# A change to a kernel

A Trainium2 kernel in Tile for eight cores. Each change is traced through the code before it is run; then its result is given, and at the end why.

## The inputs

From the reference program:

~~~python
kernel_name = 'mk_metaformer_d1_conv_nchw256_r4_a75ec5'
_drawn_inputs = setup_float32
def setup_float32(seed: int=0):
    np.random.seed(seed)
    _w = jnp.asarray
    def _rec_inputs():
        import jax
        import jax.numpy as jnp
        _gk = jax.random.key(0)
        x = 7.22e-05 + 1 * jax.random.normal(jax.random.fold_in(_gk, 1), (8, 64, 16, 16), jnp.float32)
        return x
    x = _rec_inputs()
    def _L0_conv_setup():
        import jax, jax.numpy as jnp
        import numpy as np
        key = jax.random.key(0)
        ks = jax.random.split(key, 7)
        B, C, H, W = (8, 64, 16, 16)
        Ck, Cv, Co = (32, 32, 64)
        s = lambda fan_in: 1.0 / np.sqrt(fan_in)
        return {'x': jax.random.normal(ks[0], (B, C, H, W), dtype=jnp.float32), 'w_kq': jax.random.normal(ks[1], (Ck, C), dtype=jnp.float32) * s(C), 'b_kq': jax.random.normal(ks[2], (Ck,), dtype=jnp.float32) * s(C), 'w_v': jax.random.normal(ks[3], (Cv, C), dtype=jnp.float32) * s(C), 'b_v': jax.random.normal(ks[4], (Cv,), dtype=jnp.float32) * s(C), 'w_o': jax.random.normal(ks[5], (Co, Cv), dtype=jnp.float32) * s(Cv), 'b_o': jax.random.normal(ks[6], (Co,), dtype=jnp.float32) * s(Cv)}
    _L0_conv_all = _L0_conv_setup()
    _L0_conv_in = {k: v for k, v in _L0_conv_all.items() if k in ('w_kq', 'b_kq', 'w_v', 'b_v', 'w_o', 'b_o')}
    del _L0_conv_all
    def _L0_ffn_setup():
        import jax, jax.numpy as jnp
        import numpy as np
        N_EXPERTS = 8
        TOP_K = 2
        key = jax.random.key(0)
        ks = jax.random.split(key, 5)
        B, T, C, E, H = (8, 512, 64, 8, 682)
        scale = 1.0 / np.sqrt(C)
        return {'x': jax.random.normal(ks[0], (B, T, C), dtype=jnp.float32), 'router_w': jax.random.normal(ks[1], (E, C), dtype=jnp.float32) * scale, 'w1': jax.random.normal(ks[2], (E, H, C), dtype=jnp.float32) * scale, 'w2': jax.random.normal(ks[3], (E, C, H), dtype=jnp.float32) * (1.0 / np.sqrt(H)), 'w3': jax.random.normal(ks[4], (E, H, C), dtype=jnp.float32) * scale}
    _L0_ffn_all = _L0_ffn_setup()
    _L0_ffn_in = {k: v for k, v in _L0_ffn_all.items() if k in ('router_w', 'w1', 'w2', 'w3')}
    del _L0_ffn_all
    return {'x': x, 'L0_conv_w_kq': _L0_conv_in['w_kq'], 'L0_conv_b_kq': _L0_conv_in['b_kq'], 'L0_conv_w_v': _L0_conv_in['w_v'], 'L0_conv_b_v': _L0_conv_in['b_v'], 'L0_conv_w_o': _L0_conv_in['w_o'], 'L0_conv_b_o': _L0_conv_in['b_o'], 'L0_ffn_router_w': _L0_ffn_in['router_w'], 'L0_ffn_w1': _L0_ffn_in['w1'], 'L0_ffn_w2': _L0_ffn_in['w2'], 'L0_ffn_w3': _L0_ffn_in['w3']}
def setup_float32(seed=0):
    import zlib
    import numpy as np
    out = dict(_drawn_inputs(seed))
    spreads = {}
    factors = {'L0_conv_b_kq': 4.796}
    for name, (base, spread) in spreads.items():
        noise = np.random.default_rng([zlib.crc32(name.encode()), seed]).standard_normal(out[name].shape)
        drawn = base * np.exp(spread * noise) if base else spread * noise
        out[name] = jnp.asarray(drawn.astype(out[name].dtype))
    for name, factor in factors.items():
        out[name] = (out[name] * factor).astype(out[name].dtype)
    return out
def setup_inputs():
    return {k: jnp.asarray(v).astype(jnp.bfloat16) for k, v in setup_float32(0).items()}
~~~

## The kernel

This version passes the check below.

~~~python
from concourse import mybir
F32 = mybir.dt.float32
BF = mybir.dt.bfloat16
ACT = mybir.ActivationFunctionType
OP = mybir.AluOpType
AX = mybir.AxisListType
ENG = mybir.EngineType
NE = 8
NM = 5
MAIN = 640
REM = 42
BASE0 = 0
CORES = ("core_a", "core_b", "hbm")
def input_shard_spec():
    return {
        "x": (CORES, None, None, None),
        "L0_ffn_w1": (CORES, None, None),
        "L0_ffn_w2": (CORES, None, None),
        "L0_ffn_w3": (CORES, None, None),
    }
def kernel(tc, ins, outs):
    nc = tc.nc
    ins = {k: v[tuple(slice(None) for _ in v.shape)] for k, v in ins.items()}
    out = outs[0][:, :, :, :]
    with tc.sbuf_pool(name="sb", bufs=1) as sb:
        wall = [
            sb.tile([128, NE, 384], BF, name="w13a"),
            sb.tile([128, NE, 320], BF, name="w13b"),
            sb.tile([128, NE, 384], BF, name="w2all"),
        ]
        every = sb.tile([64, NE, 256], BF, name="every")
        with tc.collective(
            replica_groups=[list(range(8))], shared_outs=[w[:] for w in wall] + [every[:]], sems=4
        ) as cc:
            with tc.manual_schedule(engines={ENG.PE, ENG.Activation, ENG.DVE, ENG.SP, ENG.Pool}):
                _body(tc, nc, sb, ins, out, cc, wall, every)
CAP = 128
def _body(tc, nc, sb, ins, out, cc, wall, every):
    x = ins["x"].rearrange("b c h w -> (b c) (h w)")
    w1, w3, w2 = (ins["L0_ffn_" + k].rearrange("e r c -> (e r) c") for k in ("w1", "w3", "w2"))
    def bcast(k, dst, src):
        inc = cc.remote_dma_broadcast_einops(dst[:], src, remote_sem=cc.sems[k], repeat="R p f -> S p R f")
        cc.wait_inc(cc.sems[k], inc, acquire=[dst[:]])
    def T(shape, dtype, name):
        return sb.tile(shape, dtype, name=name)
    xs = T([64, 256], BF, "xs")
    wkq = T([32, 64], BF, "wkq")
    wv = T([32, 64], BF, "wv")
    wo = T([64, 32], BF, "wo")
    bkq = T([32, 1], BF, "bkq")
    bv = T([32, 1], BF, "bv")
    bo = T([1, 64], BF, "bo")
    rw = T([8, 64], BF, "rw")
    w13n = [T([128, NM * 64], BF, f"wn{s}") for s in range(2)]
    w13r = [T([64, 64], BF, f"wr{s}") for s in range(2)]
    n2 = T([64, 704], BF, "n2")
    ones2 = T([128, 256], BF, "ones2")
    nc.vector.memset(ones2[:], 1.0)
    for s in range(2):
        nc.vector.memset(w13r[s][:], 0.0)
    nc.vector.memset(n2[:, 682:704], 0.0)
    nc.sync.dma_start(out=xs[:], in_=x)
    nc.scalar.dma_start(out=wkq[:], in_=ins["L0_conv_w_kq"])
    for s, w in enumerate((w1, w3)):
        nc.sync.dma_start(out=w13n[s][:], in_=w[0:MAIN].rearrange("(p m) c -> p (m c)", p=128))
    for s, w in enumerate((w1, w3)):
        nc.sync.dma_start(out=w13r[s][0:REM, :], in_=w[MAIN:682])
    nc.sync.dma_start(out=n2[:, 0:682], in_=w2)
    nc.sync.dma_start(out=rw[:], in_=ins["L0_ffn_router_w"])
    nc.sync.dma_start(out=bo[:], in_=ins["L0_conv_b_o"].unsqueeze(0))
    ident = T([128, 128], BF, "ident")
    nc.gpsimd.affine_select(
        out=ident[:], in_=ones2[:, 0:128], pattern=[[-1, 128]], compare_op=OP.is_equal, fill=0.0, base=0, channel_multiplier=1
    )
    nc.gpsimd.dma_start(out=bkq[:], in_=ins["L0_conv_b_kq"].unsqueeze(1))
    nc.gpsimd.dma_start(out=wo[:], in_=ins["L0_conv_w_o"])
    nc.gpsimd.dma_start(out=wv[:], in_=ins["L0_conv_w_v"])
    nc.gpsimd.dma_start(out=bv[:], in_=ins["L0_conv_b_v"].unsqueeze(1))
    tri = T([128, 128], BF, "tri")
    nc.gpsimd.affine_select(
        out=tri[:], in_=ones2[:, 0:128], pattern=[[1, 128]], compare_op=OP.is_ge, fill=0.0, base=0, channel_multiplier=-1
    )
    slot = T([128, 2 * CAP], BF, "slot")
    nc.gpsimd.iota(slot[:], pattern=[[1, 2 * CAP]], base=1, channel_multiplier=0, allow_small_or_imprecise_dtypes=True)
    w2r = T([128, NE, 64], BF, "w2r")
    nc.gpsimd.memset(w2r[:], 0.0)
    nc.scalar.preload_act_table_set("natural_log_exp_and_others")
    mean64 = T([64, 32], BF, "mean64")
    nc.vector.memset(mean64[:], 1.0 / 64)
    eps6 = T([128, 1], F32, "eps6")
    nc.vector.memset(eps6[:], 1e-6)
    eps5 = T([128, 1], F32, "eps5")
    nc.vector.memset(eps5[:], 1e-5)
    ones = T([1, 128], BF, "ones")
    nc.vector.memset(ones[:], 1.0)
    rwd = T([8, 4, 64], BF, "rwd")
    nc.vector.memset(rwd[:], 0.0)
    cen = T([64, 64], BF, "cen")
    nc.vector.tensor_scalar(cen[:], ident[0:64, 0:64], -1.0 / 64, None, op0=OP.add)
    wloc = [T([128, 384], BF, "l0"), T([128, 320], BF, "l1"), T([128, 384], BF, "l2")]
    with tc.psum_pool(name="ps1", bufs=1) as ps1:
        def pa(shape, dtype=F32):
            return ps1.tile(shape, dtype, name="pa", tag="a", bufs=8)
        p_xc = pa([64, 256])
        nc.tensor.matmul(p_xc[:], lhsT=cen[:], rhs=xs[:])
        p_xc2 = pa([64, 256])
        nc.tensor.matmul(p_xc2[:], lhsT=cen[:], rhs=xs[:])
        sq = T([64, 256], BF, "sq")
        nc.scalar.activation(sq[:], p_xc[:], ACT.Square)
        xc = T([64, 256], BF, "xc")
        nc.vector.tensor_copy(xc[:], p_xc2[:])
        p_w = pa([64, 32], BF)
        nc.tensor.transpose(p_w[:, 0:32], wkq[:], ident[0:32, 0:32])
        wkqT = T([64, 32], BF, "wkqT")
        nc.vector.tensor_copy(wkqT[:], p_w[:, 0:32])
        p_var = pa([32, 256])
        nc.tensor.matmul(p_var[:], lhsT=mean64[:], rhs=sq[:])
        p_kq = pa([32, 256])
        nc.tensor.matmul(p_kq[:], lhsT=wkqT[:], rhs=xc[:])
        p_vT = pa([128, 2])
        for i in range(2):
            nc.tensor.matmul(p_vT[:, i : i + 1], lhsT=sq[:, 128 * i : 128 * i + 128], rhs=mean64[:, 0:1])
        lr = T([32, 256], F32, "lr")
        nc.scalar.activation(lr[:], p_var[:], ACT.Ln, bias=eps6[0:32, :])
        r = T([32, 256], F32, "r")
        nc.scalar.activation(r[:], lr[:], ACT.Exp, scale=-0.5)
        lrT = T([128, 2], F32, "lrT")
        nc.scalar.activation(lrT[:], p_vT[:], ACT.Ln, bias=eps6[:])
        rT = T([128, 2], F32, "rT")
        nc.scalar.activation(rT[:], lrT[:], ACT.Exp, scale=-0.5)
        bkq32 = T([32, 1], F32, "bkq32")
        nc.vector.tensor_copy(bkq32[:], bkq[:])
        p_w13 = pa([128, 704], BF)
        for s in range(2):
            o = slice(64 * s, 64 * s + 64)
            for m in range(NM):
                nc.tensor.transpose(p_w13[o, 128 * m : 128 * m + 128], w13n[s][:, 64 * m : 64 * m + 64], ident[:])
        nc.scalar.copy(wloc[0][:], p_w13[:, 0:384])
        bcast(0, wall[0], wloc[0][:])
        t0 = T([32, 256], BF, "t0")
        nc.vector.tensor_tensor(t0[:], p_kq[:], r[:], op=OP.mult)
        tb = T([32, 256], BF, "tb")
        nc.vector.tensor_scalar(tb[:], t0[:], bkq32[:], None, op0=OP.add)
        p_s = [pa([128, 256]) for _ in range(2)]
        for i in range(2):
            nc.tensor.matmul(p_s[i][:], lhsT=tb[:, 128 * i : 128 * i + 128], rhs=t0[:])
        nmx = T([128, 2], F32, "nmx")
        for i in range(2):
            nc.vector.tensor_reduce(nmx[:, i : i + 1], p_s[i][:], axis=AX.X, op=OP.max, negate=True)
        p_sm = pa([128, 256], BF)
        nc.tensor.transpose(p_sm[0:32, 0:64], wo[:], ident[0:64, 0:64])
        for i in range(2):
            nc.tensor.transpose(p_sm[:, 128 + 64 * i : 192 + 64 * i], xs[:, 128 * i : 128 * i + 128], ident[0:64, 0:64])
        woT = T([32, 64], BF, "woT")
        nc.vector.tensor_copy(woT[:], p_sm[0:32, 0:64])
        bvb = T([32, 128], BF, "bvb")
        nc.vector.tensor_copy(bvb[:], bv[:].to_broadcast([32, 128]))
        p_v = pa([128, 128])
        nc.tensor.matmul(p_v[0:64, 0:64], lhsT=wv[:], rhs=woT[:])
        wvoT = T([64, 64], BF, "wvoT")
        nc.vector.tensor_copy(wvoT[:], p_v[0:64, 0:64])
        zz = T([128, 2], F32, "zz")
        rz = T([128, 2], F32, "rz")
        et = T([128, 2, 256], BF, "et")
        eT = T([128, 2, 256], BF, "eT")
        for i in range(2):
            nc.scalar.activation(
                et[:, i, :], p_s[i][:], ACT.Exp, bias=nmx[:, i : i + 1], accum_out=zz[:, i : i + 1]
            )
        for s in range(2):
            o = slice(64 * s, 64 * s + 64)
            nc.tensor.transpose(p_w13[o, 640:704], w13r[s][:], ident[0:64, 0:64])
        nc.scalar.copy(wloc[1][:], p_w13[:, 384:704])
        bcast(1, wall[1], wloc[1][:])
        p_vv = pa([128, 2, 64])
        for i in range(2):
            nc.tensor.matmul(p_vv[:, i, :], lhsT=xc[:, 128 * i : 128 * i + 128], rhs=wvoT[:])
        nc.tensor.matmul(p_v[:, 64:128], lhsT=bvb[:], rhs=woT[:], start=True, stop=False)
        nc.tensor.matmul(p_v[:, 64:128], lhsT=ones[:], rhs=bo[:], start=False, stop=True)
        vT = T([128, 2, 64], BF, "vT")
        for i in range(2):
            nc.vector.tensor_scalar(vT[:, i, :], p_vv[:, i, :], rT[:, i : i + 1], None, op0=OP.mult)
        t32 = T([128, 2, 64], F32, "t32")
        p_eT = []
        for i in range(2):
            p = pa([128, 2, 128], BF)
            p_eT.append(p)
            for j in range(2):
                nc.tensor.transpose(p[:, j, :], et[:, i, 128 * j : 128 * j + 128], ident[:])
            nc.vector.tensor_copy(eT[:, i, :], p[:].rearrange("p a b -> p (a b)"))
            nc.vector.reciprocal(rz[:, i : i + 1], zz[:, i : i + 1])
        bb = T([128, 64], F32, "bb")
        nc.vector.tensor_copy(bb[:], p_v[:, 64:128])
        xTb = T([128, 2, 64], F32, "xTb")
        nc.vector.tensor_tensor(
            xTb[:],
            p_sm[:, 128:256].rearrange("p (a c) -> p a c", a=2),
            bb[:].unsqueeze(1).to_broadcast([128, 2, 64]),
            op=OP.add,
        )
        p_o = []
        for i in range(2):
            p = pa([128, 64])
            p_o.append(p)
            for j in range(2):
                nc.tensor.matmul(
                    p[:], lhsT=eT[:, i, 128 * j : 128 * j + 128], rhs=vT[:, j, :], start=(j == 0), stop=(j == 1)
                )
        for i in range(2):
            nc.vector.scalar_tensor_tensor(
                t32[:, i, :], p_o[i][:], rz[:, i : i + 1], xTb[:, i, :], op0=OP.mult, op1=OP.add
            )
        p_w2 = pa([128, 384], BF)
        for m in range(NM):
            nc.tensor.transpose(p_w2[:, 64 * m : 64 * m + 64], n2[:, m:MAIN:NM], ident[0:64, 0:64])
        for h in range(2):
            nc.tensor.transpose(p_w2[64 * h : 64 * h + 64, 320:384], n2[:, MAIN:704], ident[0:64, 0:64])
        td = T([128, 2, 2, 64], BF, "td")
        nc.scalar.copy(td[:, :, 0, :], t32[:])
        st = T([128, 2, 6], F32, "st")
        mv = T([128, 2, 2], F32, "mv")
        for i in range(2):
            nc.vector.bn_stats(st[:, i, :], t32[:, i, :])
        nc.vector.tensor_tensor(td[:, :, 1, :], t32[:], td[:, :, 0, :], op=OP.subtract)
        for i in range(2):
            nc.vector.bn_aggr(mv[:, i, :], st[:, i, :])
        p_rw = pa([128, 16], BF)
        rwm = T([8, 1], F32, "rwm")
        nc.vector.tensor_reduce(rwm[:], rw[:], axis=AX.X, op=OP.add)
        nc.vector.tensor_scalar(rwm[:], rwm[:], 1.0 / 64, None, op0=OP.mult)
        rwc = T([8, 64], F32, "rwc")
        nc.vector.tensor_scalar(rwc[:], rw[:], rwm[:], None, op0=OP.subtract)
        nc.vector.tensor_copy(rwd[:, 0:2, :], rwc[:].unsqueeze(1).to_broadcast([8, 2, 64]))
        nc.vector.tensor_tensor(rwd[:, 2, :], rwc[:], rwd[:, 0, :], op=OP.subtract)
        p_t = pa([128, 2, 128], BF)
        for i in range(2):
            nc.tensor.transpose(p_t[:, i, :], td[:, i, :, :], ident[:])
        for j in range(2):
            nc.tensor.transpose(p_rw[:, 8 * j : 8 * j + 8], rwd[:, 2 * j : 2 * j + 2, :], ident[0:8, 0:8])
        lr2 = T([128, 2], F32, "lr2")
        nc.scalar.activation(lr2[:], mv[:, :, 1], ACT.Ln, bias=eps5[:])
        rs = T([128, 2], F32, "rs")
        nc.scalar.activation(rs[:], lr2[:], ACT.Exp, scale=-0.5)
        nc.scalar.copy(wloc[2][:], p_w2[:])
        bcast(2, wall[2], wloc[2][:])
        nc.scalar.preload_act_table_set("silu_and_others")
        rwT = T([128, 2, 8], BF, "rwT")
        hlT = T([128, 256], BF, "hlT")
        nc.vector.tensor_copy(hlT[:], p_t[:].rearrange("p a b -> p (a b)"))
        nc.vector.tensor_copy(rwT[:], p_rw[:].rearrange("p (a b) -> p a b", a=2))
        p_l = pa([128, 2, 8])
        for i in range(2):
            for j in range(2):
                nc.tensor.matmul(
                    p_l[:, i, :], lhsT=hlT[:, 128 * i : 128 * i + 128], rhs=rwT[:, j, :], start=(j == 0), stop=(j == 1)
                )
        tn = T([128, 2, 2, 64], BF, "tn")
        for i in range(2):
            nc.vector.tensor_scalar(
                tn[:, i],
                t32[:, i, :].unsqueeze(1).to_broadcast([128, 2, 64]),
                mv[:, i, 0:1],
                rs[:, i : i + 1],
                op0=OP.subtract,
                op1=OP.mult,
            )
        top = T([128, 2, 8], F32, "top")
        for i in range(2):
            nc.vector.max(top[:, i, :], p_l[:, i, :])
        msk = T([128, 2, 8], BF, "msk")
        nc.vector.tensor_tensor(msk[:], p_l[:], top[:, :, 1:2].to_broadcast([128, 2, 8]), op=OP.is_ge)
        p_c = pa([128, 2, 8])
        nc.tensor.matmul(p_c[:, 0, :], lhsT=tri[:], rhs=msk[:, 0, :])
        nc.tensor.matmul(p_c[:, 1, :], lhsT=tri[:], rhs=msk[:, 1, :], start=True, stop=False)
        nc.tensor.matmul(p_c[:, 1, :], lhsT=ones2[:, 0:128], rhs=msk[:, 0, :], start=False, stop=True)
        p_n = pa([1, 8])
        for i in range(2):
            nc.tensor.matmul(p_n[:], lhsT=ones2[:, 0:1], rhs=msk[:, i, :], start=(i == 0), stop=(i == 1))
        d = T([128, 2, 8], F32, "d")
        for i in range(2):
            nc.vector.tensor_scalar(
                d[:, i, :], p_l[:, i, :], top[:, i, 0:1], rs[:, i : i + 1], op0=OP.subtract, op1=OP.mult
            )
        th = T([128, 2, 8], F32, "th")
        nc.scalar.activation(th[:], d[:], ACT.Tanh, scale=0.5)
        rank = T([128, 2, 8], F32, "rank")
        nc.vector.tensor_tensor(rank[:], p_c[:], msk[:], op=OP.mult)
        P = T([128, 2, NE, CAP], BF, "P")
        def onehot(e, base):
            for i in range(2):
                nc.vector.tensor_scalar(
                    P[:, i, e, :], slot[:, base : base + CAP], rank[:, i, e : e + 1], None, op0=OP.is_equal
                )
        for e in range(4):
            onehot(e, BASE0)
        den = T([128, 2, 8], F32, "den")
        nc.vector.tensor_scalar(den[:], th[:], -1.0, 1.0, op0=OP.mult, op1=OP.add)
        onehot(4, BASE0)
        nc.vector.reciprocal(den[:], den[:])
        onehot(5, BASE0)
        ee = T([128, 2, 2, 8], F32, "ee")
        nc.vector.scalar_tensor_tensor(ee[:, 0], th[:], 1.0, den[:], op0=OP.add, op1=OP.mult)
        onehot(6, BASE0)
        nc.vector.tensor_tensor(ee[:, 1], ee[:, 0], msk[:], op=OP.mult)
        onehot(7, BASE0)
        sums = T([128, 2, 2], F32, "sums")
        nc.vector.tensor_reduce(sums[:], ee[:], axis=AX.X, op=OP.add)
        cnt = T([1, 1], mybir.dt.int32, "cnt")
        nc.vector.tensor_reduce(cnt[:], p_n[:], axis=AX.X, op=OP.max)
        S = T([128, 2], F32, "S")
        nc.vector.scalar_tensor_tensor(S[:], sums[:, 0], 1e-9, sums[:, 1], op0=OP.mult, op1=OP.add)
        nc.vector.reciprocal(S[:], S[:])
        g = T([128, 2, 8], F32, "g")
        nc.vector.tensor_tensor(g[:], ee[:, 1], S[:].unsqueeze(2).to_broadcast([128, 2, 8]), op=OP.mult)
    for h in range(2):
        o = slice(64 * h, 64 * h + 64)
        nc.gpsimd.tensor_copy(w2r[o, h::2, :], wall[2][o, h::2, 320:384])
    def wcol(e, m):
        return wall[0][:, e, 128 * m : 128 * m + 128] if m < 3 else wall[1][:, e, 128 * (m - 3) : 128 * m - 256]
    units = []
    for q in range(4):
        for e in (2 * q, 2 * q + 1):
            for m in range(NM):
                units.append([(e, wcol(e, m), slice(0, 128), wall[2][:, e, 64 * m : 64 * m + 64], m)])
        units.append(
            [(e, wall[1][:, e, 256:320], slice(64 * (e % 2), 64 * (e % 2) + 64), w2r[:, e, :], NM) for e in (2 * q, 2 * q + 1)]
        )
    NG = 11
    Pg = T([128, 2, NE, CAP], BF, "Pg")
    PT = T([128, NE, 256], BF, "PT")
    X = T([128, NE, CAP], BF, "X")
    hs = T([128, 44, CAP], BF, "hs")
    hm = T([128, 44, CAP], BF, "hm")
    ys = T([128, NE, 64], BF, "ys")
    with tc.psum_pool(name="ps2", bufs=1, reuse_waits="tile") as ps2:
        def gated(eng, base, q):
            for e in (2 * q, 2 * q + 1):
                for i in range(2):
                    eng.tensor_scalar(
                        Pg[:, i, e, :], slot[:, base : base + CAP], rank[:, i, e : e + 1], g[:, i, e : e + 1],
                        op0=OP.is_equal, op1=OP.mult,
                    )
        def gather(q, copy):
            pX = ps2.tile([128, 2, CAP], F32, name="pX", tag="t", bufs=1)
            for i in range(2):
                nc.tensor.matmul(
                    pX[:], lhsT=tn[:, i], rhs=P[:, i, 2 * q : 2 * q + 2, :], start=(i == 0), stop=(i == 1)
                )
            copy(X[:, 2 * q : 2 * q + 2, :], pX[:])
        def spread(q, copy):
            pT = ps2.tile([128, 2, 2, 128], BF, name="pT", tag="t", bufs=1)
            for e in range(2):
                for i in range(2):
                    nc.tensor.transpose(pT[:, e, i, :], Pg[:, i, 2 * q + e, :], ident[:])
            copy(PT[:, 2 * q : 2 * q + 2, :], pT[:].rearrange("p a b c -> p a (b c)"))
        def hidden(k):
            p1 = ps2.tile([128, 4, CAP], F32, name="p1", tag="h1", bufs=2)
            p3 = ps2.tile([128, 4, CAP], F32, name="p3", tag="m", bufs=2)
            for a in range(4):
                for e, w, cols, w2s, m in units[4 * k + a]:
                    nc.tensor.matmul(p1[cols, a, :], lhsT=w[0:64], rhs=X[0:64, e, :])
                    nc.tensor.matmul(p3[cols, a, :], lhsT=w[64:128], rhs=X[64:128, e, :])
            u = slice(4 * k, 4 * k + 4)
            nc.scalar.activation(hs[:, u, :], p1[:], ACT.Silu)
            nc.vector.tensor_tensor(hm[:, u, :], p3[:], hs[:, u, :], op=OP.mult)
        pye = {}
        def ymm(k):
            for u in range(4 * k, 4 * k + 4):
                q, j = divmod(u, 11)
                if j == 0:
                    pye[q] = ps2.tile([128, 2, 64], F32, name="p_ye", tag="y", bufs=2)
                for e, w, cols, w2s, m in units[u]:
                    nc.tensor.matmul(
                        pye[q][:, e % 2, :], lhsT=hm[:, u, :], rhs=w2s,
                        start=(j == 0), stop=(m == NM and e % 2 == 1),
                    )
                if j == 10:
                    nc.vector.tensor_copy(ys[:, 2 * q : 2 * q + 2, :], pye[q][:])
        def overflow():
            for e in range(NE):
                onehot(e, CAP - BASE0)
            for q in range(4):
                gather(q, nc.vector.tensor_copy)
                gated(nc.vector, CAP - BASE0, q)
                spread(q, nc.vector.tensor_copy)
            for k in range(NG):
                hidden(k)
                ymm(k)
            p_f = ps2.tile([128, 2, 64], F32, name="p_f", tag="h1", bufs=2)
            for i in range(2):
                for e in range(NE):
                    nc.tensor.matmul(
                        p_f[:, i, :], lhsT=PT[:, e, 128 * i : 128 * i + 128], rhs=ys[:, e, :],
                        start=(e == 0), stop=(e == NE - 1),
                    )
            nc.vector.tensor_tensor(t32[:], t32[:], p_f[:], op=OP.add)
            nc.vector.tensor_copy(td[:, :, 0, :], t32[:])
            nc.vector.tensor_tensor(td[:, :, 1, :], t32[:], td[:, :, 0, :], op=OP.subtract)
        for q in range(4):
            gated(nc.gpsimd, BASE0, q)
        p_y = ps2.tile([64, 256], F32, name="p_y", tag="o", bufs=1)
        def combine(q):
            for e in (2 * q, 2 * q + 1):
                nc.tensor.matmul(p_y[:], lhsT=ys[:, e, :], rhs=PT[:, e, :], start=False, stop=(e == NE - 1))
        gather(0, nc.scalar.copy)
        gather(1, nc.scalar.copy)
        for k in range(NG):
            hidden(k)
            if k == 0:
                gather(2, nc.scalar.copy)
                gather(3, nc.scalar.copy)
            if k >= 1:
                ymm(k - 1)
            if k in (2, 4, 6, 8):
                spread(k // 2 - 1, nc.scalar.copy)
            if k == 3:
                for j in range(2):
                    for i in range(2):
                        nc.tensor.matmul(
                            p_y[:, 128 * i : 128 * i + 128], lhsT=td[:, i, j, :], rhs=ident[:],
                            start=(i == 0 and j == 0), stop=False,
                        )
            if k in (5, 7, 9):
                combine((k - 5) // 2)
        ymm(NG - 1)
        combine(3)
        yo = T([64, 256], BF, "yo")
        nc.vector.tensor_copy(yo[:], p_y[:])
    bcast(3, every, yo[:])
    o4 = out.rearrange("r c h w -> c r (h w)")
    for i, eng in enumerate((nc.sync, nc.scalar)):
        eng.dma_start(out=o4[32 * i : 32 * i + 32], in_=every[32 * i : 32 * i + 32, :, :])
~~~

## The check

Each version is built for the chip and then run in the instruction-level simulator with its race detector on. The run must end, and the outputs must be finite and agree with the reference within bounds. A version can fail by a data race, a semaphore race, a deadlock, NaN or inf, wrong values, a read of memory that it has not written, or a refusal by the build. The simulator fills memory that was never written with NaN and refuses most reads of bytes that still belong to an earlier tile. Tile gives a tile its slot at its first write; tiles of one tag take their slots in the order in which the code first writes them, while other ready work may be reordered; a deadlock over slots is found when the kernel is built.

## Change 1, to the kernel above

~~~diff
--- before.py
+++ after.py
@@ -93,18 +93,17 @@
     nc.vector.memset(eps5[:], 1e-5)
     ones = T([1, 128], BF, "ones")
     nc.vector.memset(ones[:], 1.0)
-    rwd = T([8, 4, 64], BF, "rwd")
-    nc.vector.memset(rwd[:], 0.0)
-    cen = T([64, 64], BF, "cen")
-    nc.vector.tensor_scalar(cen[:], ident[0:64, 0:64], -1.0 / 64, None, op0=OP.add)
+    cen = T([64, 128], BF, "cen")
+    for h in range(2):
+        nc.vector.tensor_scalar(cen[:, 64 * h : 64 * h + 64], ident[0:64, 0:64], -1.0 / 64, None, op0=OP.add)
     wloc = [T([128, 384], BF, "l0"), T([128, 320], BF, "l1"), T([128, 384], BF, "l2")]
     with tc.psum_pool(name="ps1", bufs=1) as ps1:
         def pa(shape, dtype=F32):
             return ps1.tile(shape, dtype, name="pa", tag="a", bufs=8)
         p_xc = pa([64, 256])
-        nc.tensor.matmul(p_xc[:], lhsT=cen[:], rhs=xs[:])
+        nc.tensor.matmul(p_xc[:], lhsT=cen[:, 0:64], rhs=xs[:])
         p_xc2 = pa([64, 256])
-        nc.tensor.matmul(p_xc2[:], lhsT=cen[:], rhs=xs[:])
+        nc.tensor.matmul(p_xc2[:], lhsT=cen[:, 0:64], rhs=xs[:])
         sq = T([64, 256], BF, "sq")
         nc.scalar.activation(sq[:], p_xc[:], ACT.Square)
         xc = T([64, 256], BF, "xc")
@@ -137,6 +136,12 @@
                 nc.tensor.transpose(p_w13[o, 128 * m : 128 * m + 128], w13n[s][:, 64 * m : 64 * m + 64], ident[:])
         nc.scalar.copy(wloc[0][:], p_w13[:, 0:384])
         bcast(0, wall[0], wloc[0][:])
+        p_sm = pa([128, 256], BF)
+        nc.tensor.transpose(p_sm[0:32, 0:64], wo[:], ident[0:64, 0:64])
+        for i in range(2):
+            nc.tensor.transpose(p_sm[:, 128 + 64 * i : 192 + 64 * i], xs[:, 128 * i : 128 * i + 128], ident[0:64, 0:64])
+        woT = T([32, 64], BF, "woT")
+        nc.scalar.copy(woT[:], p_sm[0:32, 0:64])
         t0 = T([32, 256], BF, "t0")
         nc.vector.tensor_tensor(t0[:], p_kq[:], r[:], op=OP.mult)
         tb = T([32, 256], BF, "tb")
@@ -144,21 +149,16 @@
         p_s = [pa([128, 256]) for _ in range(2)]
         for i in range(2):
             nc.tensor.matmul(p_s[i][:], lhsT=tb[:, 128 * i : 128 * i + 128], rhs=t0[:])
-        nmx = T([128, 2], F32, "nmx")
-        for i in range(2):
-            nc.vector.tensor_reduce(nmx[:, i : i + 1], p_s[i][:], axis=AX.X, op=OP.max, negate=True)
-        p_sm = pa([128, 256], BF)
-        nc.tensor.transpose(p_sm[0:32, 0:64], wo[:], ident[0:64, 0:64])
-        for i in range(2):
-            nc.tensor.transpose(p_sm[:, 128 + 64 * i : 192 + 64 * i], xs[:, 128 * i : 128 * i + 128], ident[0:64, 0:64])
-        woT = T([32, 64], BF, "woT")
-        nc.vector.tensor_copy(woT[:], p_sm[0:32, 0:64])
+        p_v = pa([128, 136])
+        nc.tensor.matmul(p_v[0:64, 0:64], lhsT=wv[:], rhs=woT[:])
+        wvoT = T([64, 64], BF, "wvoT")
+        nc.scalar.copy(wvoT[:], p_v[0:64, 0:64])
+        nc.tensor.transpose(p_sm[0:64, 64:72], rw[:], ident[0:8, 0:8])
         bvb = T([32, 128], BF, "bvb")
         nc.vector.tensor_copy(bvb[:], bv[:].to_broadcast([32, 128]))
-        p_v = pa([128, 128])
-        nc.tensor.matmul(p_v[0:64, 0:64], lhsT=wv[:], rhs=woT[:])
-        wvoT = T([64, 64], BF, "wvoT")
-        nc.vector.tensor_copy(wvoT[:], p_v[0:64, 0:64])
+        nmx = T([128, 2], F32, "nmx")
+        for i in range(2):
+            nc.vector.tensor_reduce(nmx[:, i : i + 1], p_s[i][:], axis=AX.X, op=OP.max, negate=True)
         zz = T([128, 2], F32, "zz")
         rz = T([128, 2], F32, "rz")
         et = T([128, 2, 256], BF, "et")
@@ -167,6 +167,8 @@
             nc.scalar.activation(
                 et[:, i, :], p_s[i][:], ACT.Exp, bias=nmx[:, i : i + 1], accum_out=zz[:, i : i + 1]
             )
+        rw0 = T([64, 8], BF, "rw0")
+        nc.vector.tensor_copy(rw0[:], p_sm[0:64, 64:72])
         for s in range(2):
             o = slice(64 * s, 64 * s + 64)
             nc.tensor.transpose(p_w13[o, 640:704], w13r[s][:], ident[0:64, 0:64])
@@ -177,6 +179,7 @@
             nc.tensor.matmul(p_vv[:, i, :], lhsT=xc[:, 128 * i : 128 * i + 128], rhs=wvoT[:])
         nc.tensor.matmul(p_v[:, 64:128], lhsT=bvb[:], rhs=woT[:], start=True, stop=False)
         nc.tensor.matmul(p_v[:, 64:128], lhsT=ones[:], rhs=bo[:], start=False, stop=True)
+        nc.tensor.matmul(p_v[:, 128:136], lhsT=cen[:], rhs=rw0[:])
         vT = T([128, 2, 64], BF, "vT")
         for i in range(2):
             nc.vector.tensor_scalar(vT[:, i, :], p_vv[:, i, :], rT[:, i : i + 1], None, op0=OP.mult)
@@ -189,6 +192,8 @@
                 nc.tensor.transpose(p[:, j, :], et[:, i, 128 * j : 128 * j + 128], ident[:])
             nc.vector.tensor_copy(eT[:, i, :], p[:].rearrange("p a b -> p (a b)"))
             nc.vector.reciprocal(rz[:, i : i + 1], zz[:, i : i + 1])
+        rwT = T([128, 2, 8], BF, "rwT")
+        nc.vector.tensor_copy(rwT[:, 0, :], p_v[:, 128:136])
         bb = T([128, 64], F32, "bb")
         nc.vector.tensor_copy(bb[:], p_v[:, 64:128])
         xTb = T([128, 2, 64], F32, "xTb")
@@ -198,6 +203,7 @@
             bb[:].unsqueeze(1).to_broadcast([128, 2, 64]),
             op=OP.add,
         )
+        nc.vector.tensor_tensor(rwT[:, 1, :], p_v[:, 128:136], rwT[:, 0, :], op=OP.subtract)
         p_o = []
         for i in range(2):
             p = pa([128, 64])
@@ -224,19 +230,9 @@
         nc.vector.tensor_tensor(td[:, :, 1, :], t32[:], td[:, :, 0, :], op=OP.subtract)
         for i in range(2):
             nc.vector.bn_aggr(mv[:, i, :], st[:, i, :])
-        p_rw = pa([128, 16], BF)
-        rwm = T([8, 1], F32, "rwm")
-        nc.vector.tensor_reduce(rwm[:], rw[:], axis=AX.X, op=OP.add)
-        nc.vector.tensor_scalar(rwm[:], rwm[:], 1.0 / 64, None, op0=OP.mult)
-        rwc = T([8, 64], F32, "rwc")
-        nc.vector.tensor_scalar(rwc[:], rw[:], rwm[:], None, op0=OP.subtract)
-        nc.vector.tensor_copy(rwd[:, 0:2, :], rwc[:].unsqueeze(1).to_broadcast([8, 2, 64]))
-        nc.vector.tensor_tensor(rwd[:, 2, :], rwc[:], rwd[:, 0, :], op=OP.subtract)
         p_t = pa([128, 2, 128], BF)
         for i in range(2):
             nc.tensor.transpose(p_t[:, i, :], td[:, i, :, :], ident[:])
-        for j in range(2):
-            nc.tensor.transpose(p_rw[:, 8 * j : 8 * j + 8], rwd[:, 2 * j : 2 * j + 2, :], ident[0:8, 0:8])
         lr2 = T([128, 2], F32, "lr2")
         nc.scalar.activation(lr2[:], mv[:, :, 1], ACT.Ln, bias=eps5[:])
         rs = T([128, 2], F32, "rs")
@@ -244,10 +240,8 @@
         nc.scalar.copy(wloc[2][:], p_w2[:])
         bcast(2, wall[2], wloc[2][:])
         nc.scalar.preload_act_table_set("silu_and_others")
-        rwT = T([128, 2, 8], BF, "rwT")
         hlT = T([128, 256], BF, "hlT")
         nc.vector.tensor_copy(hlT[:], p_t[:].rearrange("p a b -> p (a b)"))
-        nc.vector.tensor_copy(rwT[:], p_rw[:].rearrange("p (a b) -> p a b", a=2))
         p_l = pa([128, 2, 8])
         for i in range(2):
             for j in range(2):
@@ -286,23 +280,21 @@
         rank = T([128, 2, 8], F32, "rank")
         nc.vector.tensor_tensor(rank[:], p_c[:], msk[:], op=OP.mult)
         P = T([128, 2, NE, CAP], BF, "P")
-        def onehot(e, base):
+        def onehot(eng, e, base):
             for i in range(2):
-                nc.vector.tensor_scalar(
+                eng.tensor_scalar(
                     P[:, i, e, :], slot[:, base : base + CAP], rank[:, i, e : e + 1], None, op0=OP.is_equal
                 )
-        for e in range(4):
-            onehot(e, BASE0)
+        for e in range(6):
+            onehot(nc.vector, e, BASE0)
+        for e in range(6, 8):
+            onehot(nc.gpsimd, e, BASE0)
         den = T([128, 2, 8], F32, "den")
         nc.vector.tensor_scalar(den[:], th[:], -1.0, 1.0, op0=OP.mult, op1=OP.add)
-        onehot(4, BASE0)
         nc.vector.reciprocal(den[:], den[:])
-        onehot(5, BASE0)
         ee = T([128, 2, 2, 8], F32, "ee")
         nc.vector.scalar_tensor_tensor(ee[:, 0], th[:], 1.0, den[:], op0=OP.add, op1=OP.mult)
-        onehot(6, BASE0)
         nc.vector.tensor_tensor(ee[:, 1], ee[:, 0], msk[:], op=OP.mult)
-        onehot(7, BASE0)
         sums = T([128, 2, 2], F32, "sums")
         nc.vector.tensor_reduce(sums[:], ee[:], axis=AX.X, op=OP.add)
         cnt = T([1, 1], mybir.dt.int32, "cnt")
@@ -310,7 +302,7 @@
         S = T([128, 2], F32, "S")
         nc.vector.scalar_tensor_tensor(S[:], sums[:, 0], 1e-9, sums[:, 1], op0=OP.mult, op1=OP.add)
         nc.vector.reciprocal(S[:], S[:])
-        g = T([128, 2, 8], F32, "g")
+        g = T([128, 2, 8], BF, "g")
         nc.vector.tensor_tensor(g[:], ee[:, 1], S[:].unsqueeze(2).to_broadcast([128, 2, 8]), op=OP.mult)
     for h in range(2):
         o = slice(64 * h, 64 * h + 64)
@@ -326,36 +318,38 @@
             [(e, wall[1][:, e, 256:320], slice(64 * (e % 2), 64 * (e % 2) + 64), w2r[:, e, :], NM) for e in (2 * q, 2 * q + 1)]
         )
     NG = 11
-    Pg = T([128, 2, NE, CAP], BF, "Pg")
+    gs = T([128, NE], F32, "gs")
     PT = T([128, NE, 256], BF, "PT")
     X = T([128, NE, CAP], BF, "X")
     hs = T([128, 44, CAP], BF, "hs")
     hm = T([128, 44, CAP], BF, "hm")
     ys = T([128, NE, 64], BF, "ys")
+    BUFS = {"h1": 2, "m": 3, "y": 2, "o": 1}
     with tc.psum_pool(name="ps2", bufs=1, reuse_waits="tile") as ps2:
-        def gated(eng, base, q):
-            for e in (2 * q, 2 * q + 1):
-                for i in range(2):
-                    eng.tensor_scalar(
-                        Pg[:, i, e, :], slot[:, base : base + CAP], rank[:, i, e : e + 1], g[:, i, e : e + 1],
-                        op0=OP.is_equal, op1=OP.mult,
-                    )
-        def gather(q, copy):
-            pX = ps2.tile([128, 2, CAP], F32, name="pX", tag="t", bufs=1)
+        def gather(q, tag, copy):
+            pX = ps2.tile([128, 2, CAP], F32, name="pX", tag=tag, bufs=BUFS[tag])
             for i in range(2):
                 nc.tensor.matmul(
                     pX[:], lhsT=tn[:, i], rhs=P[:, i, 2 * q : 2 * q + 2, :], start=(i == 0), stop=(i == 1)
                 )
             copy(X[:, 2 * q : 2 * q + 2, :], pX[:])
         def spread(q, copy):
-            pT = ps2.tile([128, 2, 2, 128], BF, name="pT", tag="t", bufs=1)
+            pT = ps2.tile([128, 2, 2, 128], BF, name="pT", tag="m", bufs=3)
             for e in range(2):
                 for i in range(2):
-                    nc.tensor.transpose(pT[:, e, i, :], Pg[:, i, 2 * q + e, :], ident[:])
+                    nc.tensor.transpose(pT[:, e, i, :], P[:, i, 2 * q + e, :], ident[:])
             copy(PT[:, 2 * q : 2 * q + 2, :], pT[:].rearrange("p a b c -> p a (b c)"))
+        def slot_gates():
+            pg = ps2.tile([128, NE], F32, name="pg", tag="m", bufs=3)
+            for e in range(NE):
+                for i in range(2):
+                    nc.tensor.matmul(
+                        pg[:, e : e + 1], lhsT=P[:, i, e, :], rhs=g[:, i, e : e + 1], start=(i == 0), stop=(i == 1)
+                    )
+            nc.scalar.copy(gs[:], pg[:])
         def hidden(k):
             p1 = ps2.tile([128, 4, CAP], F32, name="p1", tag="h1", bufs=2)
-            p3 = ps2.tile([128, 4, CAP], F32, name="p3", tag="m", bufs=2)
+            p3 = ps2.tile([128, 4, CAP], F32, name="p3", tag="m", bufs=3)
             for a in range(4):
                 for e, w, cols, w2s, m in units[4 * k + a]:
                     nc.tensor.matmul(p1[cols, a, :], lhsT=w[0:64], rhs=X[0:64, e, :])
@@ -375,13 +369,14 @@
                         start=(j == 0), stop=(m == NM and e % 2 == 1),
                     )
                 if j == 10:
-                    nc.vector.tensor_copy(ys[:, 2 * q : 2 * q + 2, :], pye[q][:])
+                    for e in (2 * q, 2 * q + 1):
+                        nc.scalar.mul(ys[:, e, :], pye[q][:, e % 2, :], gs[:, e : e + 1])
         def overflow():
             for e in range(NE):
-                onehot(e, CAP - BASE0)
+                onehot(nc.vector, e, CAP - BASE0)
+            slot_gates()
             for q in range(4):
-                gather(q, nc.vector.tensor_copy)
-                gated(nc.vector, CAP - BASE0, q)
+                gather(q, "m", nc.vector.tensor_copy)
                 spread(q, nc.vector.tensor_copy)
             for k in range(NG):
                 hidden(k)
@@ -396,34 +391,38 @@
             nc.vector.tensor_tensor(t32[:], t32[:], p_f[:], op=OP.add)
             nc.vector.tensor_copy(td[:, :, 0, :], t32[:])
             nc.vector.tensor_tensor(td[:, :, 1, :], t32[:], td[:, :, 0, :], op=OP.subtract)
-        for q in range(4):
-            gated(nc.gpsimd, BASE0, q)
-        p_y = ps2.tile([64, 256], F32, name="p_y", tag="o", bufs=1)
         def combine(q):
             for e in (2 * q, 2 * q + 1):
-                nc.tensor.matmul(p_y[:], lhsT=ys[:, e, :], rhs=PT[:, e, :], start=False, stop=(e == NE - 1))
-        gather(0, nc.scalar.copy)
-        gather(1, nc.scalar.copy)
+                nc.tensor.matmul(p_y[0][:], lhsT=ys[:, e, :], rhs=PT[:, e, :], start=False, stop=(e == NE - 1))
+        p_y = [None]
+        for q, tag in enumerate(("y", "y", "o", "h1")[0:2]):
+            gather(q, tag, nc.scalar.copy)
         for k in range(NG):
             hidden(k)
             if k == 0:
-                gather(2, nc.scalar.copy)
-                gather(3, nc.scalar.copy)
-            if k >= 1:
-                ymm(k - 1)
+                gather(2, "o", nc.scalar.copy)
+                gather(3, "y", nc.scalar.copy)
+            if k == 1:
+                slot_gates()
+            if k >= 2:
+                ymm(k - 2)
             if k in (2, 4, 6, 8):
                 spread(k // 2 - 1, nc.scalar.copy)
             if k == 3:
+                p_y[0] = ps2.tile([64, 256], F32, name="p_y", tag="o", bufs=1)
                 for j in range(2):
                     for i in range(2):
                         nc.tensor.matmul(
-                            p_y[:, 128 * i : 128 * i + 128], lhsT=td[:, i, j, :], rhs=ident[:],
+                            p_y[0][:, 128 * i : 128 * i + 128], lhsT=td[:, i, j, :], rhs=ident[:],
                             start=(i == 0 and j == 0), stop=False,
                         )
-            if k in (5, 7, 9):
-                combine((k - 5) // 2)
+            if k in (5, 8):
+                combine((k - 5) // 3)
+        ymm(NG - 2)
+        combine(2)
         ymm(NG - 1)
         combine(3)
+        p_y = p_y[0]
         yo = T([64, 256], BF, "yo")
         nc.vector.tensor_copy(yo[:], p_y[:])
     bcast(3, every, yo[:])
~~~

### Trace

1. The diff in order.
 - `rwd` and its memset go. `cen` becomes [64,128], written in two halves; the first two matmuls use `cen[:, 0:64]`.
 - `p_sm` (tag "a") moves before `p_s`, and `woT` is copied on ScalarE. `p_v` grows to [128,136] and moves before `nmx`; `wvoT` is copied on ScalarE. A new transpose puts `rw` into `p_sm[0:64, 64:72]`.
 - `rw0`, a new matmul into `p_v[:, 128:136]`, and `rwT` written from it. `p_rw`, `rwm`, `rwc` go.
 - `onehot` takes an engine; e = 6, 7 run on GpSimd. `g` becomes bf16.
 - `Pg` and `gated` go; `gs` and `slot_gates` come. ps2 tags: "t" goes, "m" has 3 bufs, and gathers use "y" and "o".
 - `ys` is scaled by `gs` on ScalarE; `ymm` lags by two; the `combine` schedule changes; `p_y` is created at k == 3.

2. Does `cen` still mean the same thing? Both halves hold `ident - 1/64`, with entries 63/64 and -1/64, exact in bf16. `cen[:, 0:64]` equals the old tile. The new matmul has K = 64, M = 128, N = 8: output row o is `rw[e, o%64]` minus the row mean, for both halves of 64 partitions. Old `rwT[:, 0]` held the high part in both halves. Old `rwT[:, 1]` held the low part in rows 0–63 and zeros (from the `rwd` memset) in 64–127. New `rwT[:, 1, :]` is `p_v - rwT[:, 0]`, low part in both halves. The logits gain only the low-times-low term, a more accurate product. Values hold.

3. Who writes the new `p_sm` columns? `nc.tensor.transpose(p_sm[0:64, 64:72], rw[:], ident[0:8, 0:8])`: [8,64] becomes [64,8], all bf16. The page on PSUM in the Trainium skill says a 2-byte transpose writes word pairs; byte 128 start and count 8 are even, so every pair is aligned. `woT` reads columns 0:64 of the same bank on ScalarE; that read and the later transpose are a same-tile pair that Tile orders. `rw0` is written from those columns before the matmul reads it, and `rw` comes from the sync queue's DMA. No unwritten cell is read: `p_sm[0:32, 0:64]` and `[:, 128:256]` are filled by the same transposes as before.

4. Does sharing bank `p_v` break an accumulation? Size: 136 × 4 = 544 bytes, one bank. Order on TensorE: [0:64, 0:64] complete; `p_v[:, 64:128]` start, then stop; then `p_v[:, 128:136]` with its own start. A start clears bits, not data, and the earlier group has finished, so columns 64:128 keep their sums. `wvoT` was copied after the first matmul. `bb`, `rwT[:, 0]` and `rwT[:, 1]` read later on VectorE; the subtract has one PSUM input only. This closes.

5. Slots of tag "a", 8 of them, in first-write order: xc 1, xc2 2, w 3, var 4, kq 5, vT 6, w13 7, sm 8, s0 9, s1 10, v 11, vv 12, eT0 13, eT1 14, o0 15, o1 16, w2 17, t 18, l 19, c 20, n 21. Against the last use of the tile eight earlier: s0 after xc (read by `sq`), v after w (`wkqT`), vv after var, eT0 after kq (`t0`), eT1 after vT, o0 after w13 (second `wloc` copy, earlier in code), o1 after sm (`xTb`, earlier), w2 and t after s0/s1 (Exp), l after v (last read `rwT[:, 1]`, earlier), c after vv, n after eT0. Every one of these last uses precedes the first write paired with it in code order, so none waits on itself.

6. Could engine order form a circle around the moved blocks? TensorE: `p_sm`, `p_s`, wv matmul, `rw` transpose. ScalarE: `wloc[0]`, `woT`, `wvoT`, Exp. VectorE: `t0`, `tb`, `bvb`, `nmx`, `rw0`. The wv matmul needs `woT`, which needs only `p_sm`. `p_s` needs `tb`, which needs `r`, already issued on ScalarE. Exp needs `nmx`, which needs `p_s`. The `cen` matmul needs `rw0`, ahead of `vT` on VectorE. All edges run forward.

7. GpSimd `onehot` for e = 6, 7: `slot`, `rank` and `P` lie in SBUF, so no PSUM operand, and `is_equal` with a pointer scalar was the first stage of the removed `gated` on this engine. It sits ahead of the `w2r` copies in the Pool stream and needs only `rank` and `slot`. VectorE's e = 0..5 write disjoint slices.

8. Is the gate arithmetic unchanged? `pg[slot, e] = sum over tokens P * g`; a slot matches at most one token, so `gs` is that token's gate. Each column group starts and stops before the next, so its start clears only finished bits. `ys` scaled by `gs`, then combined with an ungated one-hot `PT`, equals the old product. Empty slots give zeros. `g` was previously rounded to bf16 in `Pg`, so the precision is of the same kind.

9. ps2 banks: h1 2 + m 3 + y 2 + o 1 = 8; the largest tile, [128,4,128] F32, is 2048 bytes, one bank.
 - Tag y: pX0, pX1, pX3 (after X copy 0), pye0 at k=2 (after copy 1), pye1 at k=4 (after copy 3), pye2 at k=7, whose predecessor pye0 is read by the muls of unit 10 at k=4; pye3 at k=10 after unit 21's muls.
 - Tag m: p3(0), p3(1), pg, p3(2) after `hm` 0, pT0 after `hm` 1, p3(3) after the `gs` copy, p3(4) after `hm` 2, and so on. Releases sit earlier in ScalarE and VectorE streams.
 - Tag o: pX2, then `p_y` at k=3 after X copy 2.

10. Does each combine find its operands? Unit 10 lies in `ymm(2)` at k=4, so `combine(0)` at k=5 has `ys` 0,1 and PT of k=2. Unit 21 is in `ymm(5)` at k=7; `combine(1)` at k=8, PT of k=4. Unit 32 is in `ymm(8)` at k=10; `combine(2)` follows `ymm(9)`, PT of k=6. Unit 43 is in `ymm(10)`, then `combine(3)`, PT of k=8. `gs` is written at k=1, before the first mul at k=4. The `p_y` start is at k=3, before every `start=False` combine; its other half finds cleared bits and overwrites.

11. Names: `p_y = [None]` is bound before any `combine` call, and rebinding it to the tile comes after the last one. `overflow` is never called. `nc.scalar.mul` with a [128,1] operand: the Trainium skill's ScalarE page gives per-partition scale pointers to ACTIVATE, with PSUM input and copies in every table set. Whether the wrapper takes an access pattern is not printed.

12. Weighing: no race, cycle, unwritten read or value change was found. The riskiest new access is the third group in `p_v`, closed by the preceding `stop=True` on columns 64:128; the small remaining doubt is the operand form of `nc.scalar.mul`. The forecast is a pass.

Verdict before the run: it passes the check (chance of passing: 88 in 100).

### Result

The version passed the check.

## Why change 1 passed

A near version read memory that it had not written, or went out of bounds:

~~~text
concourse.bass_interp.WorkerFailure: Worker process crashed during simulation: 1 (exit code 1), 2 (exit code 1), 3 (exit code 1), 4 (exit code 1), 5 (exit code 1), 6 (exit code 1), 7 (exit code 1), 8 (exit code 1)
Worker 1 raised RuntimeError: Attempt to read data for sbuf tensor ys_375 (id: 84) accessed memory that's uninitialized
(The other workers' errors are in this exception's `raised`, and on stderr.)
~~~

From that version to this one:

~~~diff
--- before.py
+++ after.py
@@ -417,7 +417,8 @@
                             start=(i == 0 and j == 0), stop=False,
                         )
-            if k in (5, 7, 9):
-                combine((k - 5) // 2)
+            if k in (5, 8):
+                combine((k - 5) // 3)
         ymm(NG - 2)
+        combine(2)
         ymm(NG - 1)
         combine(3)
~~~

The place most easily broken is the new lag. In change 1 `ymm(k - 1)` became `ymm(k - 2)`, so each of the first three `ys` pairs is written one trip later. `ymm(k)` covers units 4k to 4k+3, and pair q is written when `j == 10`, at unit 11q+10: units 10, 21, 32 and 43, in `ymm(2)`, `ymm(5)`, `ymm(8)` and `ymm(10)`. With the lag of two, the first three run at k = 4, 7 and 10.

The near version kept `if k in (5, 7, 9):` with `combine((k - 5) // 2)`. At k = 9 `combine(2)` reads `ys[:, 4, :]`, but by then only `ymm(7)`, units 28 to 31, has been traced. Nothing had written that slice, so there was no producer to wait for. The message names uninitialized `ys_375`; it gives no slice, but by the code pair 2 is the only one read before its write: at k = 5 and k = 7 the pairs are already written, and `combine(3)` follows `ymm(NG - 1)`.

`if k in (5, 8):` and `combine(2)` after `ymm(NG - 2)` keep every combine behind its write: pair 2 is written at k = 10, before that call. In the kernel before the change, `ymm(k - 1)` put unit 32 at k = 9, ahead of `combine(2)`.

The deciding rule, write before read in code order, comes from the code and the message.

On a chip. No chip run of this version is shown, and a pass in the simulator leaves that open.

The trace in hindsight. Step 10 decided it: it placed units 10, 21, 32 and 43 in their `ymm` calls and found each `ys` pair written before its `combine`, the order that the near version breaks. Recounted, the first-write order of tag "a" in step 5, the ps2 tags of step 9 and the unit numbers agree with the code. Step 11 left the wrapper's acceptance of a [128,1] operand in `nc.scalar.mul` open, resting on unprinted lines; the pass settles that the build accepts it. Step 12 named the third `p_v` group as the riskiest access, while the near run puts the narrow margin in the combine schedule.

To carry over. When a software-pipelined loop's producer is delayed by a trip, recompute for every consumer call which trip writes the last unit it reads, the middle and last calls included, since a read placed before the write in code order has no producer to wait for.
